# A change to a kernel

A Trainium2 kernel in raw Bass. Each change is traced through the code before it is run; then its result is given, and at the end why.

## The inputs

The reference program's inputs, by name, type and shape:

~~~text
x: float32 [16, 128, 512]
ctx_2048: float32 [16, 128, 512]
mask_BxS2_ik0: int32 [16, 128]
mask_Bx1xSxS2_ff0: float32 [16, 1, 128, 128]
mask_BxS2_bf1: bool [16, 128]
L0_xattn_q_w: float32 [512, 512]
L0_xattn_q_b: float32 [512]
L0_xattn_kv_w: float32 [512, 1024]
L0_xattn_kv_b: float32 [1024]
L0_xattn_out_w: float32 [512, 512]
L0_xattn_out_b: float32 [512]
L0_xattn_postnorm_w: float32 [512]
L0_xattn_mlp_w1: float32 [512, 2048]
L0_xattn_mlp_b1: float32 [2048]
L0_xattn_mlp_w2: float32 [2048, 512]
L0_xattn_mlp_b2: float32 [512]
L1_xattn_Wq: float32 [512, 512]
L1_xattn_bq: float32 [512]
L1_xattn_Wk: float32 [512, 128]
L1_xattn_bk: float32 [128]
L1_xattn_Wv: float32 [512, 128]
L1_xattn_bv: float32 [128]
L1_xattn_Wo: float32 [512, 512]
L1_xattn_bo: float32 [512]
L1_xattn_gamma: float32 [512]
L1_xattn_beta: float32 [512]
L2_xattn_ln1_w: float32 [512]
L2_xattn_ln1_b: float32 [512]
L2_xattn_q_w: float32 [512, 512]
L2_xattn_q_b: float32 [512]
L2_xattn_k_w: float32 [512, 512]
L2_xattn_k_b: float32 [512]
L2_xattn_v_w: float32 [512, 512]
L2_xattn_v_b: float32 [512]
L2_xattn_cproj_w: float32 [512, 512]
L2_xattn_cproj_b: float32 [512]
L2_xattn_ln2_w: float32 [512]
L2_xattn_ln2_b: float32 [512]
L2_xattn_fc_w: float32 [512, 2048]
L2_xattn_fc_b: float32 [2048]
L2_xattn_proj_w: float32 [2048, 512]
L2_xattn_proj_b: float32 [512]
L3_xattn_q_w: float32 [512, 512]
L3_xattn_q_b: float32 [512]
L3_xattn_kv_w: float32 [512, 1024]
L3_xattn_kv_b: float32 [1024]
L3_xattn_out_w: float32 [512, 512]
L3_xattn_out_b: float32 [512]
L3_xattn_postnorm_w: float32 [512]
L3_xattn_mlp_w1: float32 [512, 2048]
L3_xattn_mlp_b1: float32 [2048]
L3_xattn_mlp_w2: float32 [2048, 512]
L3_xattn_mlp_b2: float32 [512]
~~~

## The kernel

This version passes the check below. Parts that the changes do not touch are left out, as marked.

~~~python
from contextlib import ExitStack
import numpy as np
import concourse.bass as bass
from concourse import mybir
ALU = mybir.AluOpType
ACT = mybir.ActivationFunctionType
AX = mybir.AxisListType
F32 = mybir.dt.float32
F32R = mybir.dt.float32r
BF16 = mybir.dt.bfloat16
I32 = mybir.dt.int32
U8 = mybir.dt.uint8
P = 128
B = 16
PAIRS = B // 2
D = 512
FB = D // P
HID = 4 * D
# ... lines 19 to 23 left out
LATENT, GQA, CROSS = "latent", "gqa", "cross"
class Layer:
    def __init__(self, n, kind, first_round, first_use, homes, probs, blocks):
# ... lines 27 to 31 left out
        self.seg = D // self.segs
        self.scale = {LATENT: 1.0 / 32, GQA: 0.25, CROSS: float(np.float32(1.0) / np.sqrt(32).astype(np.float32))}[kind]
        self.eps = 1e-5 if kind == CROSS else 1e-6
        self.homes, self.probs = homes, probs
# ... lines 36 to 46 left out
def build(nc, ins, out):
# ... lines 48 to 56 left out
    with ctx:
        def sb(name, shape, dt):
            return ctx.enter_context(nc.sbuf_tensor(name, shape, dt))
        def sem(name):
            return ctx.enter_context(nc.semaphore(name))
# ... lines 62 to 66 left out
        rounded = [sb("rounded_low", [P, 8 * 2048], F32R), sb("rounded_high", [P, 8 * 2048], F32R),
                   sb("rounded_work", [P, C_KB * KB], F32R)]
# ... lines 69 to 79 left out
        W = [slots(rounded, s, 2048) for s in range(16)]
        XC = work(rounded, 0, 2, FB, 4 * P)
# ... lines 82 to 84 left out
        XT_C = work(rounded, 0, 2, FB, 2 * P)
        k_ahead, v_ahead = slots(rounded, 6, 2, 4, 2 * P), slots(plain, 7, 2, D)
        QT = work(rounded, 48, 2, 4, 2 * P)
        V_L = [work(plain, 32 + 8 * h, 4, D) for h in range(2)]
        V_C = [work(plain, 32 + 4 * h, 2, D) for h in range(2)]
        V_G = [work(plain, 32 + 2 * h, 8, 2, 32) for h in range(2)]
        x_nat = work(plain, 56, 2, D)
        stage = work(plain, 56, FB, 4 * P)
        qk_mask = work(plain, 60, 2, 2, P)
        hidden = work(plain, 64, 2, D)
        wide_bias = work(plain, 68, D)
# ... lines 96 to 98 left out
        raw = work(plain, 72, 2, D)
        k_sum = work(plain, 24, 2 * P)
        gamma, beta = work(plain, 26, D), work(plain, 28, D)
        unit_g, unit_c = work(plain, 44, 2, D), work(plain, 28, 2, D)
        affine, first_affine = work(plain, 40, 2, D), work(plain, 16, 2, D)
        UT = work(rounded, 0, 2, FB, D)
        G = work(rounded, 16, 4, 2, D)
        res = work(plain, 32, ROWB, D)
        gelu = work(plain, 44, 2, D)
        u_nat = work(plain, 56, ROWB, D)
        head_w = {"k": slots(plain, 12, 2048), "q": slots(plain, 13, 2048), "v": slots(plain, 14, 2048)}
        def prob(y):
            return [slots(plain, y.probs + h, 4, D) for h in range(2)]
        def prob_t(y):
            return work(plain, 36, 4, D) if y.kind == GQA else slots(plain, y.probs + 2, 4, D)
        def heads_t(y):
            return slots(rounded, 15 if y.kind == GQA else y.probs + 3, 2, 2, 4, P)
        ident = sb("ident", [P, P], F32)
        cols = sb("columns", [P, 4, 44], F32)
        ones_row = sb("ones_row", [P, P], BF16)
        neg_max = sb("neg_max", [P, 2, 4, 4], F32)
        row_sum = sb("row_sum", [P, 2, 4, 4], F32)
        inv_sum = sb("inv_sum", [P, 2, 4, 4], F32)
        stats = sb("stats", [P, 2, 6], F32)
        moments = sb("moments", [P, 2, 2], F32)
        spread = sb("spread", [P, 2], F32)
        spread_eps = sb("spread_eps", [P, 2], F32)
        neg_mean = sb("neg_mean", [P, 2], F32)
        rstd = sb("rstd", [P, 2], F32)
# ... lines 128 to 133 stand in the diff
        x_of = [ins["x"], rows("x1"), rows("x2"), rows("x3")]
        q_of = [None, x_of[1], rows("x2_unit"), x_of[3]]
        u_of = [rows("u0"), q_of[2], rows("u2"), rows("u3")]
        r_of = [x_of[0], None, rows("h2"), x_of[3]]
        y_of = [x_of[1], None, x_of[3], out]
        keys_of, values_of = (nc.dram_tensor(n, [PAIRS, P, w], F32).ap() for n, w in (("cross_keys", 2048), ("cross_values", 1024)))
        ctx_split = nc.dram_tensor("ctx_split", [PAIRS, P, 2, FB, 2 * P], F32).ap()
        def group_of(t, g):
            return t[ROWB * g:ROWB * (g + 1)].rearrange("r p n -> p r n")
        filled = [sem(f"filled{i}") for i in range(4)]
        evac = [sem(f"evacuated{i}") for i in range(4)]
        s_filled = [sem(f"scores_filled{i}") for i in range(4)]
        s_free = [sem(f"scores_free{i}") for i in range(4)]
        hi_done = sem("hi_done")
        ident_zero, ones_zero, ident_done, consts, cols_loaded = sem("ident_zero"), sem("ones_zero"), sem("ident_done"), sem("consts"), sem("cols_loaded")
        maxed, exped, inverted, normed = sem("maxed"), sem("exped"), sem("inverted"), sem("normed")
        mask_loaded, mask_ready = sem("mask_loaded"), sem("mask_ready")
        qk_loaded = [sem(f"qk_mask_loaded{i}") for i in range(2)]
# ... lines 152 to 157 stand in the diff
        aff_done, aff_hi, aff_split = sem("affine_done"), sem("affine_hi"), sem("affine_split")
        k_summed, v_zeroed = sem("k_summed"), sem("v_zeroed")
        hidden_loaded = [sem(f"hidden_loaded{i}") for i in range(2)]
        bias_loaded, gb_loaded, biased, out_added = sem("bias_loaded"), sem("gamma_beta_loaded"), sem("biased"), sem("out_added")
        bn_done, aggr_done, moments_ready = sem("bn_done"), sem("aggr_done"), sem("moments_ready")
        eps_done, rstd_done, rooted = sem("eps_done"), sem("rstd_done"), sem("rooted")
        scaled, norm_ready = sem("scaled_by_gamma"), sem("norm_ready")
        u_stored = [sem(f"u_stored{i}") for i in range(2)]
        h_stored = [sem(f"h_stored{i}") for i in range(2)]
        raw_loaded = [sem(f"raw_loaded{i}") for i in range(2)]
        raw_scaled, tile_hi, tile_split = sem("raw_scaled"), sem("tile_hi"), sem("tile_split")
        u_loaded, res_loaded, res_biased = sem("u_loaded"), sem("res_loaded"), sem("res_biased")
        gelu_done, g_hi, g_ready, down_done, m_stored = sem("gelu_done"), sem("g_hi"), sem("g_ready"), sem("down_done"), sem("m_stored")
        def wait(eng, s, value):
            if value > 0:
                eng.wait_ge(s, value)
        ring = {}
        def bank(key):
            return PS[:, 4 + ring[key] % 4, :]
        def begin(pe, key):
            n = len(ring)
            ring[key] = n
            wait(pe, evac[n % 4], n // 4)
            return PS[:, 4 + n % 4, :]
        def filled_by(key):
            return filled[ring[key] % 4]
# ... lines 184 to 214 left out
        def attention_tiles(y, names):
            t = []
            a = ins[f"attention_w{y.n}"]
            if "kv" in names:
                for f in range(FB):
                    t.append((ins["attention_kv1"][f], 2 * P, W[10][:, f * 256:f * 256 + 256], W[10][:, 1024 + f * 256:1024 + f * 256 + 256], None))
            for name in [n for n in names if n != "kv"]:
                hi, lo = y.homes[name]
                for f in range(FB):
                    t.append((a[("qo" if y.kind == GQA else "kvqo").index(name), f], D, W[hi][:, f * D:(f + 1) * D], W[lo][:, f * D:(f + 1) * D],
                              y.scale if name == "q" else None))
            return t
        def mlp_tiles(y):
            t = []
            a = ins[f"mlp_w{y.n}"]
            for j in range(NBLK):
                s = y.blocks[j]
                t.append((a[j, 0], D, W[s][:, 0:D], W[s][:, D:2 * D], None))
                t.append((a[j, 1], D, W[s][:, 2 * D:3 * D], W[s][:, 3 * D:4 * D], None))
# ... lines 234 to 239 left out
        scale_order = [(key, i) for key in tile_table for i, t in enumerate(tile_table[key]) if t[4] is not None]
# ... lines 241 to 245 left out
        def split_tile(pool, key, i):
            n = first_tile[key] + i
            src, width, hi, lo, scale = tile_table[key][i]
            buf = raw[:, n % 2, 0:width]
            pool.wait_ge(raw_loaded[n % 2], 16 * (n // 2 + 1))
            if scale is not None:
                pool.tensor_scalar(buf, buf, scale, 1.0, ALU.mult, ALU.mult).then_inc(raw_scaled, 1)
                pool.wait_ge(raw_scaled, scale_order.index((key, i)) + 1)
            pool.tensor_copy(hi, buf).then_inc(tile_hi, 1)
            pool.wait_ge(tile_hi, n + 1)
            pool.tensor_tensor(lo, buf, hi.bitcast(F32), ALU.subtract).then_inc(tile_split, 1)
        def tiles_ready(pe, key, i):
            pe.wait_ge(tile_split, first_tile[key] + i + 1)
        def three_passes(pe, dst, lhs, rhs, first, last):
            for n, (i, j) in enumerate(((1, 0), (0, 1), (0, 0))):
                mm = pe.matmul(dst, lhs(i), rhs(j), start=first and n == 0, stop=last and n == 2, skip_group_check=True)
            return mm
        def weight(y, name, h, f, lo, hi):
            if name in ("gk", "gv"):
                at = 1024 * h + 256 * f + (P if name == "gv" else 0)
                return W[10][:, at + lo:at + hi]
# ... lines 267 to 273 stand in the diff
                tiles_ready(pe, *{"k": (("kv", 2), 3), "v": (("kv", 2), 7), "q": (("qo", 2), 3), "o": (("qo", 2), 7)}[name])
            else:
                tiles_ready(pe, ("a", y.n), 3 if y.n == 0 else 4 * "kvqo".index(name) + 3)
        def pe_inputs(pe, y, p):
            if y.n == 0:
                pe.wait_ge(xc_ready, p + 1)
                return
            if y.kind == CROSS:
                pe.wait_ge(aff_split, 2 * p + 2)
            else:
                pe.wait_ge(c_loaded, 16 * (c_index(y, p) + 1))
                wait_evac(pe, ("X", y.n, p, 0))
                wait_evac(pe, ("X", y.n, p, 1))
        def pe_turn_x(pe, y, p):
            for i in range(2):
                dst = begin(pe, ("X", y.n, p, i))
                pe.wait_ge(x_loaded[i], 16 * (x_index(y, p) + 1))
                for f in range(FB):
                    mm = pe.transpose(dst[:, f * P:(f + 1) * P], x_nat[:, i, f * P:(f + 1) * P], ident[:, :])
                mm.then_inc(filled_by(("X", y.n, p, i)), 1)
        def pe_keys(pe, y, p, i):
            if i == 0 and y.kind != CROSS:
                pe_inputs(pe, y, p)
            if p == 0:
                pe_weights(pe, y, "kv" if y.kind == GQA else "k")
            key = ("K", y.n, p, i)
            dst = begin(pe, key)
            if y.kind == LATENT:
                for f in range(FB):
                    mm = three_passes(pe, dst, lambda h: weight(y, "k", h, f, i * P, i * P + P), lambda h: XC[:, h, f, :], f == 0, f == FB - 1)
            elif y.kind == GQA:
                for f in range(FB):
                    mm = three_passes(pe, dst[:, 0:2 * P], lambda h: weight(y, "gk", h, f, 0, P), lambda h: XC[:, h, f, 0:2 * P],
                                      f == 0, f == FB - 1)
            else:
                for j in range(2):
                    t = 2 * i + j
                    for f in range(FB):
                        mm = three_passes(pe, dst[:, j * 256:j * 256 + 256], lambda h: weight(y, "k", h, f, t * P, t * P + P),
                                          lambda h: XC[:, h, f, 0:2 * P], f == 0, f == FB - 1)
            mm.then_inc(filled_by(key), 1)
        def pe_queries(pe, y, p, i):
# ... lines 316 to 319 left out
            x_t = XT_C if y.kind == CROSS else XC[:, :, :, 2 * P:4 * P]
            key = ("Q", y.n, p, i)
            dst = begin(pe, key)
            for j in range(2):
                t = 2 * i + j
                for f in range(FB):
                    mm = three_passes(pe, dst[:, j * 256:j * 256 + 256], lambda h: weight(y, "q", h, f, t * P, t * P + P),
                                      lambda h: x_t[:, h, f, :], f == 0, f == FB - 1)
            mm.then_inc(filled_by(key), 1)
        def pe_values(pe, y, p, i):
# ... lines 330 to 332 left out
            dst = begin(pe, key)
            if y.kind == GQA:
                for b in range(2):
                    for f in range(FB):
                        mm = three_passes(pe, dst[:, b * P:(b + 1) * P], lambda h: XC[:, h, f, b * P:(b + 1) * P],
                                          lambda h: weight(y, "gv", h, f, 0, P), f == 0, f == FB - 1)
            else:
                for f in range(FB):
                    mm = three_passes(pe, dst, lambda h: XC[:, h, f, i * P:(i + 1) * P], lambda h: weight(y, "v", h, f, 0, D),
                                      f == 0, f == FB - 1)
            mm.then_inc(filled_by(key), 1)
        def pe_scores(pe, y, p, k):
# ... lines 345 to 347 left out
            if y.kind == GQA:
                wait_evac(pe, ("K", y.n, p, 0))
                wait_evac(pe, ("Q", y.n, p, s))
            elif y.kind == LATENT:
                wait_evac(pe, ("K", y.n, p, 2 * s))
                wait_evac(pe, ("K", y.n, p, 2 * s + 1))
# ... lines 354 to 358 left out
            width = D // n_blk
            for i in range(n_blk):
                c = n_blk * s + i
                for r in range(4):
                    if i == 0:
                        wait(pe, s_free[r], u)
                    part = slice(32 * r, 32 * r + 32)
# ... lines 366 to 371 left out
                    dst = PS[:, r, i * width:(i + 1) * width]
                    if y.kind != CROSS:
                        dst = dst.rearrange("p (x n) -> p x n", x=2)
                    mm = three_passes(pe, dst, lambda h: QT[part, h, c, b * P:(b + 1) * P], key_t, i == 0, y.kind == GQA and i == n_blk - 1)
                    if y.kind == GQA and i == n_blk - 1:
                        mm.then_inc(s_filled[r], 1)
            if y.kind != GQA:
                pe.wait_ge(mask_ready, mask_index(y, p) + 1)
                for r in range(4):
                    part = slice(32 * r, 32 * r + 32)
                    dst = PS[:, r, :].rearrange("p (i n) -> p i n", i=n_blk)[:, :, 0:P]
                    pe.matmul(dst, ones_row[part, :], mask_row[part, p % 2, b, :].unsqueeze(1).broadcast_to([32, n_blk, P]),
                              start=False, stop=True, skip_group_check=True).then_inc(s_filled[r], 1)
        def pe_turn_probs(pe, y, p, k):
            R = y.round(p, k)
            pr = prob(y)[R % 2]
            for r in range(4):
                key = ("T", R, r)
                dst = begin(pe, key)
                pe.wait_ge(normed, 4 * R + r + 1)
                for t in range(4):
                    mm = pe.transpose(dst[:, t * P:(t + 1) * P], pr[:, r, t * P:(t + 1) * P], ident[:, :])
                mm.then_inc(filled_by(key), 1)
        def pe_attend(pe, y, p, k):
# ... lines 396 to 399 left out
            dst = begin(pe, key)
# ... lines 401 to 409 left out
            for i in range(n_blk):
                c = n_blk * s + i
                for t in range(n_t):
                    for r in range(4):
# ... lines 414 to 421 left out
                        mm = pe.matmul(dst[32 * r:32 * r + 32, i * P:(i + 1) * P], v, pt[:, r, at:at + P],
                                       start=t == 0, stop=t == n_t - 1, skip_group_check=True)
            mm.then_inc(filled_by(key), 1)
        def pe_out(pe, y, b):
            if b == 0:
                pe_weights(pe, y, "o")
            p = b // 2
            for k in range(y.per_pair):
                if of_round(y, k)[0] == b % 2:
                    wait_evac(pe, ("O", y.round(p, k)))
            key = ("out", y.n, b)
            dst = begin(pe, key)
            ot = heads_t(y)
            for f in range(FB):
                mm = three_passes(pe, dst, lambda h: ot[:, b % 2, h, f, :], lambda h: weight(y, "o", h, f, 0, D), f == 0, f == FB - 1)
            mm.then_inc(filled_by(key), 1)
        def pe_turn_u(pe, m, g, f):
            key = ("u", m.g0 + g, f)
            dst = begin(pe, key)
            if f == 0:
                pe.wait_ge(u_loaded, 16 * (m.g0 + g + 1))
# ... lines 443 to 451 stand in the diff
            pe_keys(pe, y, 0, 3)
            pe_queries(pe, y, 0, 1)
            for i in range(4):
                pe_values(pe, y, 0, i)
            for p in range(PAIRS):
                more = p + 1 < PAIRS
                pe_scores(pe, y, p, 1)
                pe_turn_probs(pe, y, p, 0)
                if more and y.n:
                    pe_turn_x(pe, y, p + 1)
                if p:
                    pe_out(pe, y, 2 * p - 1)
                pe_attend(pe, y, p, 0)
                if more:
                    pe_keys(pe, y, p + 1, 0)
                    pe_keys(pe, y, p + 1, 1)
                pe_scores(pe, y, p, 2)
                pe_turn_probs(pe, y, p, 1)
# ... lines 470 to 480 left out
                if more:
                    pe_keys(pe, y, p + 1, 2)
# ... lines 483 to 486 left out
                if more:
                    pe_keys(pe, y, p + 1, 3)
# ... lines 489 to 497 left out
        def pe_gqa(pe, y):
            pe_keys(pe, y, 0, 0)
# ... lines 500 to 503 left out
            for i in range(2):
                pe_keys(pe, L[2], 0, i)
            for i in range(2):
                pe_values(pe, L[2], 0, i)
            for p in range(PAIRS):
# ... lines 509 to 515 left out
                if more:
                    pe_keys(pe, y, p + 1, 0)
                    pe_keys(pe, L[2], p + 1, 0)
# ... lines 519 to 521 left out
                if more:
                    pe_keys(pe, L[2], p + 1, 1)
# ... lines 524 to 566 left out
        def pe_mlp(pe, m):
            y = m.y
            def up(g, j):
# ... lines 570 to 578 left out
                dst = begin(pe, key)
                home = W[y.blocks[j]]
                for f in range(FB):
                    mm = three_passes(pe, dst, lambda h: home[:, h * D + f * P:h * D + (f + 1) * P], lambda h: UT[:, h, f, :],
                                      f == 0, f == FB - 1)
                mm.then_inc(filled_by(key), 1)
            def down(g, j):
# ... lines 586 to 588 left out
                home = W[y.blocks[j]]
                for r in range(ROWB):
                    if j == 0:
                        wait(pe, s_free[r], m.u0 + g)
                    mm = three_passes(pe, PS[:, r, :], lambda h: G[:, j % 4, h, r * P:(r + 1) * P],
                                      lambda h: home[:, (2 + h) * D:(3 + h) * D], j == 0, j == NBLK - 1)
                    if j == NBLK - 1:
                        mm.then_inc(s_filled[r], 1)
                if j < NBLK - 1:
                    mm.then_inc(down_done, 1)
# ... lines 599 to 610 left out
        def act_copy(act, key, dst):
            wait_filled(act, key)
            act.activation(dst, bank(key), ACT.Copy).then_inc(evac_of(key), 1)
# ... lines 614 to 616 left out
        def act_exp(act, y, p, k, r):
# ... lines 618 to 623 left out
            for g in range(y.segs):
                part = slice(g * y.seg, (g + 1) * y.seg)
                gqa = y.kind == GQA
                last = act.activation(pr[:, r, part], pr[:, r, part] if gqa else PS[:, r, part], ACT.Exp, scale=-1.0 if gqa else 1.0,
# ... lines 628 to 641 left out
        def act_keys(act, y, p, i):
            key = ("K", y.n, p, i)
# ... lines 644 to 646 left out
            elif y.kind == GQA:
                act.activation(k_sum, bank(key)[:, 0:2 * P], ACT.Identity, bias=col(y, 4)).then_inc(k_summed, 1)
                act.wait_ge(k_summed, p + 1)
                act.activation(KT_G[p % 2][:, 0, 0, :], k_sum, ACT.Copy, scale=even[:, 0:1])
                act.activation(KT_G[p % 2][:, 0, 1, :], k_sum, ACT.Copy, scale=odd[:, 0:1]).then_inc(hi_done, hi_count(key))
# ... lines 652 to 665 left out
        def act_values(act, y, p, i):
            key = ("V", y.n, p, i)
            if y.kind == GQA:
# ... lines 669 to 672 left out
                act.activation(V_G[p % 2][:, :, 0, 0:16], src[:, :, 0, :], ACT.Copy)
                act.activation(V_G[p % 2][:, :, 1, 16:32], src[:, :, 1, :], ACT.Copy).then_inc(evac_of(key), 1)
# ... lines 675 to 680 left out
        def act_x(act, y, p, i):
# ... lines 682 to 689 left out
            else:
                act.activation(XC[:, 0, :, 2 * P + i * P:2 * P + (i + 1) * P], bank(key).rearrange("p (f n) -> p f n", f=FB),
                               ACT.Copy).then_inc(hi_done, hi_count(key))
        def act_stage(act, p):
            act.wait_ge(stage_loaded, 16 * (p + 1))
            if p:
                wait_filled(act, ("V", 0, p - 1, 3))
                act.wait_ge(ctx_stored, 16 * p)
            for f in range(0, FB, 2):
                act.activation(XC[:, 0, f:f + 2, :], stage[:, f:f + 2, :], ACT.Copy).then_inc(xc_hi, 1)
        def act_turn_u(act, m, g, f):
            key, y = ("u", m.g0 + g, f), m.y
            wait_filled(act, key)
            if y.kind == CROSS:
                wait(act, aff_split, 2 * PAIRS + FB * g + f - 1)
                act.activation(affine[:, f % 2, :], bank(key), ACT.Identity, bias=col(y, 16 + f), scale=col(y, 12 + f)).then_inc(evac_of(key), 1)
            else:
                act.activation(UT[:, 0, f, :], bank(key), ACT.Copy, scale=col(y, 12 + f)).then_inc(hi_done, hi_count(key))
        def act_round(act, y, p, k, turned, between, of=None):
            if turned:
                act_probs(act, of or y, *turned, 0)
            if k is not None:
                act_exp(act, y, p, k, 0)
            if turned:
                act_probs(act, of or y, *turned, 2)
            if k is not None:
                act_exp(act, y, p, k, 1)
            between()
            if k is not None:
                act_exp(act, y, p, k, 2)
# ... lines 720 to 730 stand in the diff
            act_keys(act, y, 0, 1)
            act_queries(act, y, 0, 0)
            act_round(act, y, 0, 0, None, nothing)
            act_keys(act, y, 0, 2)
            act_keys(act, y, 0, 3)
            act_queries(act, y, 0, 1)
            act_values(act, y, 0, 0)
            act_values(act, y, 0, 2)
            for p in range(PAIRS):
                more = p + 1 < PAIRS
                def inputs():
                    if more and y.n:
                        act_x(act, y, p + 1, 0)
                        act_x(act, y, p + 1, 1)
                    elif more:
                        act_stage(act, p + 1)
                act_round(act, y, p, 1, (p, 0), inputs)
                act_heads(act, y, p, 0)
                if more:
                    act_keys(act, y, p + 1, 0)
                    act_keys(act, y, p + 1, 1)
                act_round(act, y, p, 2, (p, 1), nothing)
                if more:
                    act_queries(act, y, p + 1, 0)
                else:
                    act_turn_u(act, M[y.n], 0, 0)
                    act_turn_u(act, M[y.n], 0, 1)
                act_heads(act, y, p, 1)
                if more:
                    act_values(act, y, p + 1, 0)
                act_round(act, y, p, 3, (p, 2), nothing)
                if more:
                    act_keys(act, y, p + 1, 2)
                else:
                    act_turn_u(act, M[y.n], 0, 2)
                    act_turn_u(act, M[y.n], 0, 3)
# ... lines 767 to 772 stand in the diff
                    act_queries(act, y, p + 1, 1)
                    act_values(act, y, p + 1, 2)
        def act_gqa(act, y):
            act_keys(act, y, 0, 0)
            act_queries(act, y, 0, 0)
            act_round(act, y, 0, 0, None, nothing)
            act_queries(act, y, 0, 1)
            act_values(act, y, 0, 0)
            for i in range(2):
                act_keys(act, L[2], 0, i)
            act_values(act, L[2], 0, 0)
            act.wait_ge(m_stored, 64 * GROUPS)
            for p in range(PAIRS):
                more = p + 1 < PAIRS
                def inputs():
                    for i in range(2):
                        act_x(act, *((y, p + 1) if more else (L[2], 0)), i)
                def next_inputs():
                    if not more:
# ... lines 792 to 809 left out
                    act_values(act, L[2], p + 1, 0)
                act_heads(act, y, p, 2)
                act_round(act, *((y, p + 1) if more else (L[2], 0)), 0, (p, 3), nothing, y)
                next_inputs()
                if more:
                    act_queries(act, y, p + 1, 1)
                act_heads(act, y, p, 3)
        def act_cross(act, y):
            for p in range(PAIRS):
                more = p + 1 < PAIRS
                def inputs():
                    if p + 2 < PAIRS:
                        act_x(act, y, p + 2, 0)
                        act_x(act, y, p + 2, 1)
                act_round(act, y, p, 1, (p, 0), nothing)
                if more:
                    for i in range(2):
                        act_queries(act, y, p + 1, i)
                else:
# ... lines 829 to 834 stand in the diff
        def act_mlp(act, m):
            y = m.y
            for g in range(GROUPS):
                for j in range(NBLK):
                    key = ("h", m.g0 + g, j)
                    wait_filled(act, key)
                    wait(act, g_ready, (m.g0 + g) * NBLK + j - 1)
                    act.activation(gelu[:, j % 2, :], bank(key), ACT.Gelu_apprx_tanh, bias=col(y, 28 + j)).then_inc(evac_of(key), 1)
                if g + 1 < GROUPS:
# ... lines 844 to 849 stand in the diff
            R, u = y.round(p, k), y.use(p, k)
            dve.wait_ge(s_filled[r], u + 1)
            src = PS[:, r, :]
            if y.kind == GQA:
                pr = prob(y)[R % 2]
                b = of_round(y, k)[0]
                if k == 0 and r == 0:
                    dve.wait_ge(qk_loaded[p % 2], 16 * (p // 2 + 1))
                for g in range(4):
                    part = slice(g * P, (g + 1) * P)
                    last = dve.tensor_tensor_reduce(pr[:, r, part], src[:, part], qk_mask[:, p % 2, b, :], -1.0, 3.0e38, ALU.add, ALU.min,
                                                    accum_out=neg_max[:, R % 2, r, g:g + 1])
                last.then_inc(s_free[r], 1)
                return
            dve.tensor_reduce(neg_max[:, R % 2, r, 0:y.segs], src.rearrange("p (g n) -> p g n", g=y.segs), AX.X, ALU.max,
                              negate=True).then_inc(maxed, 1)
        def dve_copy(dve, key, dst):
            wait_filled(dve, key)
            dve.tensor_copy(dst, bank(key)).then_inc(evac_of(key), 1)
        def dve_probs(dve, y, p, k, r):
            dve_copy(dve, ("T", y.round(p, k), r), prob_t(y)[:, r, :])
        def dve_invert(dve, y, p, k):
            R, u = y.round(p, k), y.use(p, k)
            for half in range(2):
                for r in (2 * half, 2 * half + 1):
# ... lines 875 to 878 left out
                dve.reciprocal(inv_sum[:, R % 2, 2 * half:2 * half + 2, 0:y.segs],
                               row_sum[:, R % 2, 2 * half:2 * half + 2, 0:y.segs]).then_inc(inverted, 1)
# ... lines 881 to 894 left out
        def dve_heads(dve, y, p, k):
# ... lines 896 to 901 left out
            for i in range(n_blk):
                c = n_blk * s + i
                last = dve.scalar_tensor_tensor(out=ot[:, b, 1, c, :], in0=bank(key)[:, i * P:(i + 1) * P], scalar=col(y, 8 + c),
                                                in1=ot[:, b, 0, c, :].bitcast(F32), op0=ALU.add, op1=ALU.subtract)
            last.then_inc(evac_of(key), 1)
        def dve_keys(dve, y, p, i):
            key = ("K", y.n, p, i)
            wait_hi(dve, key)
            if y.kind == LATENT:
                dve.scalar_tensor_tensor(out=KT_L[:, 1, i, :], in0=bank(key), scalar=col(y, 4 + i), in1=KT_L[:, 0, i, :].bitcast(F32),
                                         op0=ALU.add, op1=ALU.subtract).then_inc(evac_of(key), 1)
            elif y.kind == GQA:
                for e, keep in enumerate((even, odd)):
                    last = dve.scalar_tensor_tensor(out=KT_G[p % 2][:, 1, e, :], in0=k_sum, scalar=keep[:, 0:1],
                                                    in1=KT_G[p % 2][:, 0, e, :].bitcast(F32), op0=ALU.mult, op1=ALU.subtract)
                last.then_inc(evac_of(key), 1)
            else:
                for j in range(2):
                    t = 2 * i + j
                    last = dve.scalar_tensor_tensor(out=k_ahead[:, 1, t, :], in0=bank(key)[:, j * 256:j * 256 + 256], scalar=col(y, 4 + t),
                                                    in1=k_ahead[:, 0, t, :].bitcast(F32), op0=ALU.add, op1=ALU.subtract)
                last.then_inc(evac_of(key), 1)
        def dve_queries(dve, y, p, i):
            key = ("Q", y.n, p, i)
            wait_hi(dve, key)
            for j in range(2):
                t = 2 * i + j
                last = dve.scalar_tensor_tensor(out=QT[:, 1, t, :], in0=bank(key)[:, j * 256:j * 256 + 256], scalar=col(y, t),
                                                in1=QT[:, 0, t, :].bitcast(F32), op0=ALU.add, op1=ALU.subtract)
# ... lines 931 to 937 left out
        def dve_x(dve, y, p, i):
            key = ("X", y.n, p, i)
            at = 2 * P + i * P
            if y.kind == CROSS:
                wait_evac(dve, key)
                four = aff_rows(p, i).rearrange("p (f n) -> p f n", f=FB)
                hi, lo = (XT_C[:, h, :, i * P:(i + 1) * P] for h in range(2))
                dve.tensor_copy(hi, four).then_inc(aff_hi, 1)
                dve.wait_ge(aff_hi, 2 * p + i + 1)
                dve.tensor_tensor(lo, four, hi.bitcast(F32), ALU.subtract).then_inc(aff_split, 1)
            else:
                wait_hi(dve, key)
                dve.tensor_tensor(XC[:, 1, :, at:at + P], bank(key).rearrange("p (f n) -> p f n", f=FB),
                                  XC[:, 0, :, at:at + P].bitcast(F32), ALU.subtract).then_inc(evac_of(key), 1)
        def dve_stage(dve, p):
            for f in range(0, FB, 2):
                dve.wait_ge(xc_hi, 2 * p + f // 2 + 1)
                last = dve.tensor_tensor(XC[:, 1, f:f + 2, :], stage[:, f:f + 2, :], XC[:, 0, f:f + 2, :].bitcast(F32), ALU.subtract)
            last.then_inc(xc_ready, 1)
        def dve_turn_u(dve, m, g, f):
            key, y = ("u", m.g0 + g, f), m.y
            if y.kind == CROSS:
# ... lines 960 to 963 left out
                dve.tensor_tensor(UT[:, 1, f, :], affine[:, f % 2, :], UT[:, 0, f, :].bitcast(F32), ALU.subtract).then_inc(aff_split, 1)
            else:
                wait_hi(dve, key)
                dve.scalar_tensor_tensor(out=UT[:, 1, f, :], in0=bank(key), scalar=col(y, 12 + f), in1=UT[:, 0, f, :].bitcast(F32),
                                         op0=ALU.mult, op1=ALU.subtract).then_inc(evac_of(key), 1)
# ... lines 969 to 978 left out
            dve.wait_ge(bn_done, rt + 1)
            dve.bn_aggr(moments[:, i, :], stats[:, i, :]).then_inc(aggr_done, 1)
            dve.wait_ge(aggr_done, rt + 1)
            if y.kind == LATENT:
                dve.scalar_tensor_tensor(out=spread[:, i:i + 1], in0=moments[:, i, 0:1], scalar=moments[:, i, 0:1], in1=moments[:, i, 1:2],
                                         op0=ALU.mult, op1=ALU.add).then_inc(moments_ready, 1)
            else:
                dve.tensor_scalar(neg_mean[:, i:i + 1], moments[:, i, 0:1], -1.0, None, ALU.mult)
                dve.tensor_copy(spread[:, i:i + 1], moments[:, i, 1:2]).then_inc(moments_ready, 1)
        def dve_out(dve, y, b):
            key = ("out", y.n, b)
            wait_filled(dve, key)
            dve.wait_ge(biased, y.b0 + b + 1)
            dve.tensor_tensor(hidden[:, b % 2, :], bank(key), hidden[:, b % 2, :], ALU.add).then_inc(evac_of(key), 1)
            wait_evac(dve, key)
            dve_moments(dve, y, b)
        def dve_again(dve, y, b):
            dve.wait_ge(norm_ready, b + 1)
# ... lines 997 to 1006 stand in the diff
            dve_keys(dve, y, 0, 0)
            dve_keys(dve, y, 0, 1)
            dve_queries(dve, y, 0, 0)
            dve_round(dve, y, 0, 0, None, lambda: dve_keys(dve, y, 0, 2))
            dve_keys(dve, y, 0, 3)
            dve_queries(dve, y, 0, 1)
            dve_values(dve, y, 0, 1)
            for p in range(PAIRS):
                more = p + 1 < PAIRS
                dve_values(dve, y, p, 3)
                def inputs():
                    if more and y.n:
                        dve_x(dve, y, p + 1, 0)
                        dve_x(dve, y, p + 1, 1)
                    elif more:
                        dve_stage(dve, p + 1)
                dve_round(dve, y, p, 1, (p, 0), inputs)
                if p:
# ... lines 1025 to 1126 left out
        def dve_mlp(dve, m):
            y = m.y
            for g in range(GROUPS):
                gg = m.g0 + g
                for j in range(NBLK):
# ... lines 1132 to 1143 left out
                    dve.tensor_tensor(G[:, j % 4, 1, :], gelu[:, j % 2, :], G[:, j % 4, 0, :].bitcast(F32), ALU.subtract).then_inc(g_ready, 1)
# ... lines 1145 to 1170 left out
        def pool_rstd(pool, rt, eps):
# ... lines 1172 to 1175 left out
            pool.tensor_tensor(rstd[:, i:i + 1], spread_eps[:, i:i + 1], minus_half[:, :], ALU.pow).then_inc(rstd_done, 1)
# ... lines 1177 to 1201 left out
        def pool_mlp_tiles(pool, y, lo, hi):
            for i in range(lo, hi):
# ... lines 1204 to 1292 left out
        def pool_mlp(pool, m):
            y = m.y
            pool.wait_ge(bias_loaded, 16 * ({0: 1, 2: 4, 3: 6}[y.n] + 1))
            for g in range(GROUPS):
                gg = m.g0 + g
                pool.wait_ge(res_loaded, 16 * (gg + 1))
                for r in range(ROWB):
                    last = pool.tensor_tensor(res[:, r, :], res[:, r, :], wide_bias, ALU.add)
# ... lines 1301 to 1317 left out
        def sp_mask(sp, y, p):
            m = mask_index(y, p)
            wait(sp, mask_ready, m)
            src, dst = (ins["mask_BxS2_bf1"], mask_u8) if y.kind == CROSS else (ins["mask_BxS2_ik0"], mask_i32)
            sp.dma_start(dst[0:P:32, :], src[2 * p:2 * p + 2].rearrange("b n -> (b n)").unsqueeze(0).broadcast_to([4, 2 * P])).then_inc(mask_loaded, 16)
        def sp_qk_mask(sp, p):
            sp.dma_start(qk_mask[:, p % 2], ins["mask_Bx1xSxS2_ff0"][2 * p:2 * p + 2].rearrange("b o q k -> (o q) b k")).then_inc(qk_loaded[p % 2], 16)
# ... lines 1325 to 1327 left out
        def sp_c(sp, y, p):
            sp.dma_start(XC[:, :, :, 0:2 * P].bitcast(F32), ctx_split[p]).then_inc(c_loaded, 16)
        def sp_stage(sp, p):
            sp.dma_start(stage, ins["inputs_t"][p]).then_inc(stage_loaded, 16)
        def sp_hidden(sp, y, b):
            sp.dma_start(hidden[:, b % 2, :], x_of[y.n][b]).then_inc(hidden_loaded[b % 2], 16)
        def sp_wide(sp, name):
            sp.dma_start(wide_bias, ins[name].rearrange("(a n) -> a n", a=1).broadcast_to([P, D])).then_inc(bias_loaded, 16)
# ... lines 1336 to 1360 left out
        def sp_first_rows(sp, y):
            m = M[y.n]
            if y.n == 0:
                sp.wait_ge(xc_ready, PAIRS)
# ... lines 1365 to 1375 left out
        def sp_latent(sp, y):
            for p in range(PAIRS):
# ... lines 1378 to 1383 left out
                if more and not y.n:
                    sp.wait_ge(xc_ready, p + 2)
                    sp.dma_start(ctx_split[p + 1], XC[:, :, :, 0:2 * P].bitcast(F32)).then_inc(ctx_stored, 16)
                    if far:
                        sp_stage(sp, p + 2)
# ... lines 1389 to 1415 left out
        def sp_keys_ahead(sp, p):
            for i in range(2):
                wait_evac(sp, ("K", 2, p, i))
# ... lines 1419 to 1430 left out
        def sp_gqa(sp, y):
            sp.wait_ge(s_filled[3], M[0].u0 + GROUPS)
            for t, name in ((gamma, "gamma"), (beta, "beta")):
                sp.dma_start(t, ins[f"L1_xattn_{name}"].rearrange("(a n) -> a n", a=1).broadcast_to([P, D])).then_inc(gb_loaded, 16)
# ... lines 1435 to 1623 left out
            dve_mlp(dve, M[3])
        @block.gpsimd
        def _(pool):
            pool.memset(ident[:, :], 0.0).then_inc(ident_zero, 1)
            pool.memset(minus_half[:, :], -0.5).then_inc(consts, 1)
            pool.wait_ge(ident_zero, 1)
            pool.affine_select(out=ident[:, :], in_=ident[:, :], compare_op=ALU.not_equal, fill=1.0, base=0,
                               pattern=[[-1, P]], channel_multiplier=1).then_inc(ident_done, 1)
            pool.wait_ge(consts, N_CONSTS)
            for i in range(4):
                split_tile(pool, ("a", 0), i)
            pool_latent(pool, L[0])
            pool_mlp(pool, M[0])
            pool_gqa(pool, L[1])
            pool_cross(pool, L[2])
            pool_mlp(pool, M[2])
            pool_latent(pool, L[3])
            pool_mlp(pool, M[3])
# ... lines 1642 to 1649 stand in the diff
            sp_mask(sp, L[0], 0)
            load_tile(sp, ("a", 0), 0)
            load_tile(sp, ("a", 0), 1)
            sp.wait_ge(xc_ready, 1)
            sp.dma_start(ctx_split[0], XC[:, :, :, 0:2 * P].bitcast(F32)).then_inc(ctx_stored, 16)
            sp_stage(sp, 1)
            sp_wide(sp, "L0_xattn_out_b")
            for b in range(2):
                sp_hidden(sp, L[0], b)
            load_tile(sp, ("a", 0), 2)
            load_tile(sp, ("a", 0), 3)
            sp_mask(sp, L[0], 1)
            sp_latent(sp, L[0])
            sp_mlp(sp, M[0])
            sp_gqa(sp, L[1])
            sp_before_cross(sp, L[2])
            sp_cross(sp, L[2])
            sp_mlp(sp, M[2])
# ... lines 1668 to 1670 left out
def laid_out(inputs):
# ... lines 1672 to 1676 left out
    take["inputs_t"] = np.ascontiguousarray(both.transpose(1, 5, 4, 0, 2, 3)).reshape(PAIRS, P, FB, 4 * P)
# ... lines 1678 to 1683 left out
    def grouped(w):
        return np.ascontiguousarray(w.reshape(-1, 8, 4, 16).transpose(0, 2, 1, 3)).reshape(-1, D)
    for n in (0, 1, 2, 3):
# ... lines 1687 to 1712 left out
        w1 = w1.reshape(FB, P, NBLK, P).transpose(2, 1, 0, 3).reshape(NBLK, P, D)
        take[f"mlp_w{n}"] = np.stack([w1, w2.reshape(NBLK, P, D)], 1)
    take["bias_columns"] = columns
    return {n: np.ascontiguousarray(v) for n, v in take.items()}
def kernel(**inputs):
# ... lines 1718 to 1721 left out
    ins = {n: nc.dram_tensor(n, a.shape, mybir.dt.from_np(a.dtype), kind="ExternalInput").ap() for n, a in arrays.items()}
    out = nc.dram_tensor("out", (B, P, D), F32, kind="ExternalOutput").ap()
    build(nc, ins, out)
    r = _run(nc, [arrays], core_ids=[0])
    return r.results[0]["out"]
~~~

## The check

Each version is built for the chip and then run in the instruction-level simulator with its race detector on. The run must end, and the outputs must be finite and agree with the reference within bounds. A version can fail by a data race, a semaphore race, a deadlock, NaN or inf, wrong values, a read of memory that it has not written, or a refusal by the build. The simulator fills memory that was never written with NaN and refuses most reads of bytes that still belong to an earlier tile.

## Change 1, to the kernel above

~~~diff
--- before.py
+++ after.py
@@ -128,6 +128,7 @@
         minus_half = sb("minus_half", [P, 1], F32)
         even = sb("even", [P, 1], F32)
         odd = sb("odd", [P, 1], F32)
+        warm = sb("warm", [P, 6], F32)
         PS = ctx.enter_context(nc.psum_tensor("banks", [P, 8, D], F32))
         def rows(name):
             return nc.dram_tensor(name, [B, P, D], F32).ap()
@@ -152,6 +153,7 @@
         stage_loaded, xc_hi, xc_ready, ctx_stored = sem("stage_loaded"), sem("xc_hi"), sem("xc_ready"), sem("ctx_stored")
         head_loaded = {n: sem(f"head_{n}_loaded") for n in "kqv"}
         head_hi, head_ready = sem("head_hi"), sem("head_ready")
+        first_loaded, first_ready = sem("first_half_loaded"), sem("first_half_ready")
         k_stored, v_stored = sem("k_ahead_stored"), sem("v_ahead_stored")
         kt_loaded, vc_loaded = ([sem(f"{n}_loaded{i}") for i in range(2)] for n in ("cross_keys", "cross_values"))
         c_loaded, x_loaded = sem("c_loaded"), [sem(f"x_loaded{i}") for i in range(2)]
@@ -267,7 +269,7 @@
             return W[y.homes[name][h]][:, f * D + lo:f * D + hi]
         def pe_weights(pe, y, name):
             if y.n == 0 and name != "o":
-                pe.wait_ge(head_ready, "kqv".index(name) + 1)
+                pe.wait_ge(head_ready, "kqv".index(name) + 2)
             elif y.kind == GQA:
                 tiles_ready(pe, *{"kv": (("a", 1), 3), "q": (("a", 1), 7), "o": (("o", 1), 3)}[name])
             elif y.kind == CROSS:
@@ -443,9 +445,22 @@
             for r in range(ROWB):
                 mm = pe.transpose(dst[:, r * P:(r + 1) * P], u_nat[:, r, f * P:(f + 1) * P], ident[:, :])
             mm.then_inc(filled_by(key), 1)
+        def pe_first_keys(pe, y):
+            dst = [begin(pe, ("K", y.n, 0, i)) for i in range(2)]
+            for half in range(2):
+                pe.wait_ge(xc_ready if half else first_ready, 1)
+                pe.wait_ge(head_ready, half + 1)
+                for i in range(2):
+                    for f in (2 * half, 2 * half + 1):
+                        mm = three_passes(pe, dst[i], lambda h: weight(y, "k", h, f, i * P, i * P + P), lambda h: XC[:, h, f, :], f == 0, f == FB - 1)
+                    if half:
+                        mm.then_inc(filled_by(("K", y.n, 0, i)), 1)
         def pe_latent(pe, y):
-            pe_keys(pe, y, 0, 0)
-            pe_keys(pe, y, 0, 1)
+            if y.n == 0:
+                pe_first_keys(pe, y)
+            else:
+                pe_keys(pe, y, 0, 0)
+                pe_keys(pe, y, 0, 1)
             pe_queries(pe, y, 0, 0)
             pe_scores(pe, y, 0, 0)
             pe_keys(pe, y, 0, 2)
@@ -720,11 +735,20 @@
                 act_exp(act, y, p, k, 3)
         def nothing():
             pass
+        def act_warm(act, n, func):
+            act.activation(warm[:, n:n + 1], minus_half[:, :], func)
         def act_latent(act, y):
             if y.n == 0:
                 act.wait_ge(consts, N_CONSTS)
-                act_stage(act, 0)
-                for i, name in enumerate("kqv"):
+                act_warm(act, 0, ACT.Exp)
+                for half in range(2):
+                    f = slice(2 * half, 2 * half + 2)
+                    act.wait_ge(stage_loaded if half else first_loaded, 16)
+                    act.activation(XC[:, 0, f, :], stage[:, f, :], ACT.Copy).then_inc(xc_hi, 1)
+                    w = slice(2 * D * half, 2 * D * half + 2 * D)
+                    act.wait_ge(head_loaded["k"], 16 * (half + 1))
+                    act.activation(W[y.homes["k"][0]][:, w], head_w["k"][:, w], ACT.Copy).then_inc(head_hi, 1)
+                for i, name in enumerate("qv"):
                     act.wait_ge(head_loaded[name], 16)
                     act.activation(W[y.homes[name][0]], head_w[name], ACT.Copy, scale=y.scale if name == "q" else 1.0).then_inc(head_hi, 1)
             act_keys(act, y, 0, 0)
@@ -767,6 +791,8 @@
                 act_heads(act, y, p, 2)
                 if more:
                     act_keys(act, y, p + 1, 3)
+                if not more:
+                    act_warm(act, 1 if y.n == 0 else 5, ACT.Gelu_apprx_tanh)
                 act_round(act, y, p + 1, 0 if more else None, (p, 3), nothing)
                 act_heads(act, y, p, 3)
                 if more:
@@ -829,6 +855,8 @@
                     for f in range(FB):
                         act_turn_u(act, M[y.n], 0, f)
                 act_heads(act, y, p, 0)
+                if not more:
+                    act_warm(act, 3, ACT.Gelu_apprx_tanh)
                 act_round(act, y, p + 1, 0 if more else None, (p, 1), nothing)
                 inputs()
                 act_heads(act, y, p, 1)
@@ -844,6 +872,7 @@
                     for f in range(FB):
                         act_turn_u(act, m, g + 1, f)
                 elif y.n < 3:
+                    act_warm(act, 2 if y.n == 0 else 4, ACT.Exp)
                     act_x(act, L[y.n + 1], 0, 0)
                     act_x(act, L[y.n + 1], 0, 1)
         def dve_max(dve, y, p, k, r):
@@ -997,10 +1026,18 @@
             dve_moments(dve, y, b, 1)
         def dve_latent(dve, y):
             if y.n == 0:
-                dve_stage(dve, 0)
-                for i, name in enumerate("kqv"):
+                hi, lo = y.homes["k"]
+                for half in range(2):
+                    f = slice(2 * half, 2 * half + 2)
+                    dve.wait_ge(xc_hi, half + 1)
+                    dve.tensor_tensor(XC[:, 1, f, :], stage[:, f, :], XC[:, 0, f, :].bitcast(F32),
+                                      ALU.subtract).then_inc(xc_ready if half else first_ready, 1)
+                    w = slice(2 * D * half, 2 * D * half + 2 * D)
+                    dve.wait_ge(head_hi, half + 1)
+                    dve.tensor_tensor(W[lo][:, w], head_w["k"][:, w], W[hi][:, w].bitcast(F32), ALU.subtract).then_inc(head_ready, 1)
+                for i, name in enumerate("qv"):
                     hi, lo = y.homes[name]
-                    dve.wait_ge(head_hi, i + 1)
+                    dve.wait_ge(head_hi, i + 3)
                     dve.scalar_tensor_tensor(out=W[lo], in0=head_w[name], scalar=y.scale if name == "q" else 1.0, in1=W[hi].bitcast(F32),
                                              op0=ALU.mult, op1=ALU.subtract).then_inc(head_ready, 1)
             dve_mask(dve, y, 0)
@@ -1642,8 +1679,12 @@
         @block.sync
         def _(sp):
             sp.dma_start(cols[:, :, :], ins["bias_columns"]).then_inc(cols_loaded, 16)
-            sp_stage(sp, 0)
-            for i, name in enumerate("kqv"):
+            for half in range(2):
+                f = slice(2 * half, 2 * half + 2)
+                sp.dma_start(stage[:, f, :], ins["inputs_t"][0][:, f, :]).then_inc(stage_loaded if half else first_loaded, 16)
+                sp.dma_start(head_w["k"].rearrange("p (f n) -> p f n", f=FB)[:, f, :],
+                             ins["attention_w0"][0][f].rearrange("f p n -> p f n")).then_inc(head_loaded["k"], 16)
+            for i, name in enumerate("qv"):
                 sp.dma_start(head_w[name].rearrange("p (f n) -> p f n", f=FB),
                              ins["attention_w0"]["kvqo".index(name)].rearrange("f p n -> p f n")).then_inc(head_loaded[name], 16)
             sp.wait_ge(consts, N_CONSTS)
~~~

### Trace

1. The diff, hunk by hunk.
- Setup: new SBUF tensor `warm` [P, 6] fp32, 24 bytes per partition; new semaphores `first_loaded` and `first_ready`.
- `pe_weights`: the threshold on `head_ready` goes from index + 1 to index + 2.
- `pe_first_keys` replaces the first two `pe_keys` calls of layer 0; it touches ring banks 4 and 5, `first_ready`, `xc_ready` and `head_ready`.
- `act_latent`: `act_warm` is added, and the first stage and the `k` weight are rounded in halves; it touches `first_loaded`, `stage_loaded`, `head_loaded["k"]`, `xc_hi` and `head_hi`.
- Further `act_warm` calls in the latent, cross and MLP code, columns 1 to 5.
- `dve_latent`: low parts in halves; it touches `first_ready`, `xc_ready` and `head_ready`.
- Sync queue: four half loads into `stage` and `head_w["k"]`, then `q` and `v`.

2. `warm`. Column 0 is written by layer 0, 1 and 5 by the last pair of layers 0 and 3, 3 by the last pair of the cross layer, and 2 and 4 by the last MLP group of layers 0 and 2. The largest index, 5, fits a width of 6. The source `minus_half` is a pool memset that increments `consts`, and `act.wait_ge(consts, N_CONSTS)` stands before the first call. Only ScalarE writes `warm` and no printed line reads it. Exp and Gelu of -0.5 are finite. The space and semaphore totals cannot be formed, because the lines are left out; the growth is 24 bytes and two semaphores.

3. `pe_first_keys`, banks. Do two open accumulation groups disturb each other? `begin` gives n = 0 and n = 1, so banks 4 and 5, with `wait(pe, evac[...], 0)` issuing nothing. The Trainium skill's PSUM page says a first matmul clears written bits only over its own 2 KiB bank. Half 0 runs f = 0, 1 for i = 0 and then i = 1, with start on f == 0, n == 0. Half 1 runs f = 2, 3 without start and stops at f == 3. Each group starts once in its own bank. `filled` rises once per key, in half 1, and the ring order K0, K1 is unchanged. The lambdas are used in the same trip, so f and i are current.

4. `pe_first_keys`, operands. Half 0 reads `XC[:, h, f, :]` for f = 0, 1 and weight columns f*D + i*P up to 2*D. The DVE writes `XC[:, 1, f, :]` with f = 0:2 and increments `first_ready`, then `W[lo][:, 0:1024]` and increments `head_ready` to 1. The high parts precede them through `xc_hi` and `head_hi`. Half 1 waits for `xc_ready` 1 and `head_ready` 2, and covers 1024:2048. Every byte read is written and waited for.

5. `head_ready` and `head_hi` counts. ScalarE raises `head_hi` to 1, 2 (k halves), 3 (q), 4 (v). The DVE waits half + 1, then i + 3, giving 1, 2, 3, 4. `head_ready` goes 1, 2, 3, 4 and `pe_weights` asks k 2, q 3, v 4. They agree. Any other wait on these in left-out lines cannot be checked.

6. `xc_hi`, `xc_ready` and `stage_loaded`. The halves take `xc_hi` to 2, as `act_stage(act, 0)` did; `dve_stage` for p = 1 waits 3 and 4. `xc_ready` gets one increment, in half 1. `stage_loaded` gets 16 from the second half, and `sp_stage(sp, 1)` brings 32, which `act_stage` for p = 1 expects. Does `sp_stage(sp, 1)` overwrite `stage` too early? It follows `sp.wait_ge(xc_ready, 1)`, which the DVE raises after reading half 1, and the half-0 read is earlier on that engine; the skill's PSUM page calls the VectorE queue strict FIFO. That closes.

7. The half loads of `stage`. Half 0 increments `first_loaded` and half 1 `stage_loaded`: one semaphore each, and ScalarE waits with `act.wait_ge(stage_loaded if half else first_loaded, 16)`. While half 1 is in flight, nothing else increments `first_loaded`. The shapes agree at [128, 2, 512] on both sides. This pair is sound.

8. The half loads of `k`. The view `head_w["k"].rearrange("p (f n) -> p f n", f=FB)[:, f, :]` and the source `[0][f].rearrange("f p n -> p f n")` are both [128, 2, 512], with partitions in dim 0. Both trips end with `.then_inc(head_loaded["k"], 16)`. Is the second issued only after the first has been consumed? The sync queue runs: `cols`, stage half 0, k half 0, stage half 1, k half 1, q, v, and only then `sp.wait_ge(consts, N_CONSTS)`. No wait separates the two k loads, so both can be in flight on one semaphore.

9. The reader: `act.wait_ge(head_loaded["k"], 16 * (half + 1))`. On half 0 this asks for 16, while up to 32 single increments may be arriving from two transfers. The skill's DMA page says a transfer's 16 comes from engines finishing independently, and that two transfers in flight sharing a semaphore can pass such a wait before the first has wholly landed. For example, 12 increments of k half 0 and 4 of k half 1 make 16. Then `act.activation(W[...][:, 0:1024], head_w["k"][:, 0:1024], ACT.Copy)` reads partitions that half 0 has not yet written.

10. Does another wait order it? Before that wait ScalarE has waited only on `consts` and `first_loaded`. `first_loaded` belongs to stage half 0, queued ahead of k half 0, and says nothing about k half 0. The second k transfer is held by nothing ScalarE does. The skill also says completion is not FIFO per issuing engine. So the value 16 can be met by different increments. The half-1 wait for 32 is sound, as it is the full sum. The `q` and `v` loads have a semaphore each, and the earlier single k load had one transfer.

11. Remaining warm calls. Each sits between ScalarE instructions and increments nothing, so no count moves. The one in the MLP is under `elif y.n < 3`, ahead of `act_x`, touching only `warm`. The DVE's half-0 product uses `W[hi][:, w]` after `head_hi` 1; it inherits the early read of step 9 but adds no new fault.

12. Weighing. The banks, the renumbered counts and the `warm` writes close. The single open fault is `head_loaded["k"]`: two transfers in flight on it with an intermediate wait at 16. It is present on every schedule as an ambiguous wait and is met near the start of the run. The same lines also leave the read of `head_w["k"]` unordered, but the cause is the wait that mixed increments can satisfy, so a semaphore race is the forecast form.

Verdict before the run: it fails with a semaphore race (chance of passing: 7 in 100).

### Result

The version failed with a semaphore race.

~~~text
SemaphoreRace: Activation (I-20563) waits for semaphore $134 head_k_loaded >= 16, which can be met by SP (I-32918) (incremented it to 16) and also by SP (I-32920) (incremented it to 32): on hardware the wait may pass after either.
~~~

## Trying a fix

Steps 8 to 10 already found this fault. The message's waiter, Activation (I-20563) on `head_k_loaded >= 16`, is the half-0 wait; SP (I-32918) and SP (I-32920), reaching 16 and 32, are the two `k` half loads. A repair can give each load its own semaphore, which keeps both in flight.

~~~diff
--- before.py
+++ after.py
@@ -155,4 +155,5 @@
         head_hi, head_ready = sem("head_hi"), sem("head_ready")
         first_loaded, first_ready = sem("first_half_loaded"), sem("first_half_ready")
+        first_k_loaded = sem("first_half_k_loaded")
         k_stored, v_stored = sem("k_ahead_stored"), sem("v_ahead_stored")
         kt_loaded, vc_loaded = ([sem(f"{n}_loaded{i}") for i in range(2)] for n in ("cross_keys", "cross_values"))
@@ -747,5 +748,5 @@
                     act.activation(XC[:, 0, f, :], stage[:, f, :], ACT.Copy).then_inc(xc_hi, 1)
                     w = slice(2 * D * half, 2 * D * half + 2 * D)
-                    act.wait_ge(head_loaded["k"], 16 * (half + 1))
+                    act.wait_ge(head_loaded["k"] if half else first_k_loaded, 16)
                     act.activation(W[y.homes["k"][0]][:, w], head_w["k"][:, w], ACT.Copy).then_inc(head_hi, 1)
                 for i, name in enumerate("qv"):
@@ -1684,5 +1685,5 @@
                 sp.dma_start(stage[:, f, :], ins["inputs_t"][0][:, f, :]).then_inc(stage_loaded if half else first_loaded, 16)
                 sp.dma_start(head_w["k"].rearrange("p (f n) -> p f n", f=FB)[:, f, :],
-                             ins["attention_w0"][0][f].rearrange("f p n -> p f n")).then_inc(head_loaded["k"], 16)
+                             ins["attention_w0"][0][f].rearrange("f p n -> p f n")).then_inc(head_loaded["k"] if half else first_k_loaded, 16)
             for i, name in enumerate("qv"):
                 sp.dma_start(head_w[name].rearrange("p (f n) -> p f n", f=FB),
~~~

Each half load of `k` now raises a semaphore that no other printed transfer raises, and each wait asks for its full 16, so only the intended load can meet it. The `head_hi` and `head_ready` counts stay as they were. The patch adds one semaphore to a total that cannot be formed from the printed lines. A left-out wait on `head_ready` or `head_loaded["k"]` that kept an old count is the other risk. Both look small. Chance of passing: 88 in 100.

The patched version passed the check.

The pass confirms that the two half loads of `k` no longer meet at one count, and that one semaphore more still builds; the patched version was not run on a chip. The patch cures the fault. It adds no wait and gives up no overlap: both halves may still be in flight. The left-out waits that the forecast worried about did no harm in this check. No other printed place needs the same mend.

## Why change 1 failed

The Trainium skill's DMA page gives the deciding rule: a transfer's 16 increments come from engines that finish independently, so a wait for part of the sum on a semaphore shared by two transfers in flight proves neither landed. Before the change one transfer filled `head_w["k"]`, and 16 was its full count. A chip would be exposed too: the skill reports stale partitions on trn2 from such sharing. This kernel on a chip: not run.

The trace in hindsight. The forecast of the trace was right, by the real cause. Steps 8 and 9 decided it, and step 10 ruled out any other ordering; all three hold. The recounts agree: `head_ready` runs 1 to 4 against thresholds 2, 3, 4.

Steps 2 and 5 left the space and semaphore totals and the unseen waits open. The patched version, with one semaphore more, passed the build and the simulator, which settles those doubts for the check. Step 12's unordered read of `head_w["k"]` is the same fault seen from the data side; the patched version no longer has it.

To carry over. When one DMA load is split into parts that can be in flight together, check that each part whose arrival is awaited before the others has a semaphore of its own; issue order on one queue does not make the first 16 belong to the first part.
